# A change to a kernel

A Trainium2 kernel in raw Bass. Each change is traced through the code before it is run; then its result is given, and at the end why.

## The inputs

From the reference program:

~~~python
kernel_name = 'mk_early_fusion_d1_tok_img1024_r4_10bf60'
~~~

The reference program's inputs, by name, type and shape:

~~~text
x: float32 [32, 256, 64, 2]
txt: float32 [32, 77, 256]
L0_tok_log_dt: float32 [256]
L0_tok_inv_A_real: float32 [256, 64]
L0_tok_A_imag: float32 [256, 64]
L0_tok_B_ri: float32 [256, 64, 2]
L0_attn_w_attn: float32 [256, 768]
L0_attn_b_attn: float32 [768]
L0_attn_w_proj: float32 [256, 256]
L0_attn_b_proj: float32 [256]
L0_ffn_ln_g: float32 [256]
L0_ffn_ln_b: float32 [256]
L0_ffn_bn_g: float32 [256]
L0_ffn_bn_b: float32 [256]
L0_ffn_bn_mean: float32 [256]
L0_ffn_bn_var: float32 [256]
L0_ffn_Wr: float32 [256, 8]
L0_ffn_br: float32 [8]
L0_ffn_W_down: float32 [8, 256, 64]
L0_ffn_b_down: float32 [8, 64]
L0_ffn_W_up: float32 [8, 64, 256]
L0_ffn_b_up: float32 [8, 256]
~~~

## The kernel

This version passes the check below. Parts that the changes do not touch are left out, as marked.

~~~python
import concourse.bass as bass
from concourse import mybir
from collections import namedtuple
from contextlib import ExitStack
F32 = mybir.dt.float32
F16 = mybir.dt.float16
BF16 = mybir.dt.bfloat16
U32 = mybir.dt.uint32
ALU = mybir.AluOpType
ACT = mybir.ActivationFunctionType
AX = mybir.AxisListType
P = 128
BATCH, HK, NS, D = 32, 256, 64, 256
TXT = 77
SEQ = HK + TXT
SEQP = 3 * P
HEADS, DH = 16, 16
# ... lines 18 to 23 stand in the diff
HPC = 16
CHUNKS = HP // HPC
LV = 128
SQUARINGS = 7
QT = [(0, TXT), (TXT, TXT + P), (TXT + P, SEQ)]
KT = [(0, 0), (P, P), (2 * P, 2 * P)]
W0, W1, W2 = SEQ, SEQ - P, SEQ - 2 * P
def build_tokens(nc, x, log_dt, inv_a, a_imag, b_ri, scratch):
    x_v = x.rearrange("c (h q) n r -> c h (q n r)", q=2)
    scr_v = scratch.rearrange("c (h q) l -> q c h l", q=2)
    ctx = ExitStack()
    with ctx:
        def sb(name, shape, dt=F32):
            return ctx.enter_context(nc.sbuf_tensor(name, shape, dt))
        def sem(name):
            return ctx.enter_context(nc.semaphore(name))
# ... lines 40 to 64 left out
        tp = ctx.enter_context(nc.psum_tensor("tp", [P, 2, 512], F32))
        kp = [[ctx.enter_context(nc.psum_tensor(f"kp{q}{s}", [P, 4, LV], F32)) for s in range(2)] for q in range(2)]
# ... lines 67 to 89 left out
        LINKS = 1 + 4 * SQUARINGS
# ... lines 91 to 102 left out
        with nc.Block() as block:
            @block.sync
            def _(sp):
# ... lines 106 to 130 left out
            def _(pool):
# ... lines 132 to 134 left out
                pool.affine_select(out=ident[:], in_=ident[:], compare_op=ALU.not_equal, fill=1.0, base=0,
                                   pattern=[[-1, P]], channel_multiplier=1).then_inc(ident_set, 1)
# ... lines 137 to 160 left out
            def _(act):
# ... lines 162 to 172 left out
                def body(k, m, q):
# ... lines 174 to 177 left out
                    for g in range(4):
                        act.wait_ge(k_ready, 4 * k + g + 1)
                        for par in range(2):
                            rows = slice(64 * par, 64 * par + 64)
# ... lines 182 to 184 left out
            def _(dve):
                n = [0]
                def step(ins):
# ... lines 188 to 234 left out
                def body(k, m, q):
                    hs = bass.ds(HPC * k, HPC)
                    base = LINKS * k
# ... lines 238 to 243 left out
                    for s in range(SQUARINGS):
# ... lines 245 to 256 left out
                        ins = dve.tensor_tensor(hi, hi, tmp, ALU.add)
# ... lines 258 to 267 left out
            def _(pe):
                pe.wait_ge(ident_set, 2)
                pe.wait_ge(pre_ready, 4)
                for j in range(4):
                    ins = pe.transpose(tp[:, 0, P * j:P * j + P], pre[:, j].rearrange("p q n -> p (q n)"), ident[:])
# ... lines 273 to 275 left out
                def turn_c(k, m, q):
# ... lines 277 to 279 left out
                    for ri in range(2):
                        for t in range(4):
                            src = xin[q][:, t, :].rearrange("p (f r) -> p r f", r=2)[:, ri, :]
                            ins = pe.transpose(tp[:, ri, P * t:P * t + P], src, ident[:])
                    ins.then_inc(ct_ready, 1)
                turn_c(0, 0, 0)
                def body(k, m, q):
# ... lines 287 to 290 left out
                    for g in range(4):
                        if not (isinstance(k, int) and k == 0 and g < 2):
                            pe.wait_ge(k_taken, 8 * k + 2 * g - 2)
                        pe.sem_inc(pe_passed, 1)
                        for h in range(4 * g, 4 * g + 4):
                            for par in range(2):
                                rows = slice(64 * par, 64 * par + 64)
                                for ri in range(2):
                                    ins = pe.matmul(kp[par][g % 2][rows, h % 4, :],
                                                    a[q][rows, ri, h, :, :].rearrange("p i c -> p (i c)"),
                                                    v[q][rows, ri, h, :], start=ri == 0, stop=ri == 1)
# ... lines 302 to 317 stand in the diff
def batch(m, e):
    return Batch(2 * m + e, m + e // 2, e % 2)
def live(b):
    return not isinstance(b.at, int) or 0 <= b.at < BATCH
# ... lines 322 to 329 left out
def need(eng, sem, count):
    if not isinstance(count, int) or count > 0:
# ... lines 332 to 343 stand in the diff
            k += len(SLICES)
# ... lines 345 to 353 stand in the diff
    with ctx:
        def sb(name, shape, dt=F32):
            return ctx.enter_context(nc.sbuf_tensor(name, shape, dt))
        def sem(name):
            return ctx.enter_context(nc.semaphore(name))
# ... lines 359 to 371 stand in the diff
        lng = sb("lng", [P, CD])
        lnb = sb("lnb", [P, CD])
        bng = sb("bng", [P, CD])
        bnb = sb("bnb", [P, CD])
        bnm = sb("bnm", [P, CD])
        bnv = sb("bnv", [P, CD])
        bns = sb("bns", [P, CD])
        bnt = sb("bnt", [P, CD])
        h = sb("h", [P, 3, D])
        stats = sb("stats", [P, 3, 6])
        mv = sb("mv", [P, 3, 2])
# ... lines 383 to 395 stand in the diff
        on = sb("on", [P, 3, D])
        ont = sb("ont", [P, CD, SEQ])
        res = sb("res", [P, 3, D])
        h2 = sb("h2", [P, 3, D])
        stats2 = sb("stats2", [P, 3, 6])
# ... lines 401 to 403 left out
        zn = sb("zn", [P, 3, D])
        zt = sb("zt", [P, CD, SEQ])
        zsum = sb("zsum", [P, CD])
        zb = sb("zb", [P, CD])
# ... lines 408 to 414 left out
        wd = sb("wd", [P, CD, HID])
        wu = sb("wu", [HID + 1, D])
        bd = sb("bd", [HID, 1])
        hid = sb("hid", [HID + 1, SEQ])
# ... lines 419 to 432 stand in the diff
        var_ready = sem("var_ready")
        rstd_ready = sem("rstd_ready")
# ... lines 435 to 448 stand in the diff
        stats2_ready = sem("stats2_ready")
        mv2_ready = sem("mv2_ready")
# ... lines 451 to 458 left out
        esum_ready = sem("esum_ready")
        gate_ready = sem("gate_ready")
# ... lines 461 to 467 stand in the diff
                col = "(c p) -> p c"
# ... lines 469 to 475 stand in the diff
                sp.dma_start(brt[:], b_r.unsqueeze(0).broadcast_to([P, EXPERTS])).then_inc(weights_in, 16)
                for dst, src in ((lng, ln_g), (lnb, ln_b), (bng, bn_g), (bnb, bn_b), (bnm, bn_mean), (bnv, bn_var)):
                    sp.dma_start(dst[:], src.rearrange(col, p=P), allow_slow_non_contiguous=True).then_inc(weights_in, 16)
                sp.wait_ge(pool_set, NEED_POOL)
                sp.wait_ge(dve_set, 1)
# ... lines 481 to 483 left out
                def body(m, e):
# ... lines 485 to 489 left out
                        sp.sem_inc(passed["sp"], 1)
                        load(h, b, h_in)
                    b = batch(m, e - 1)
                    if live(b):
                        need(sp, taken["pr2"], b.at)
                        sp.sem_inc(passed["sp"], 1)
                        load(res, b, res_in)
                    b = batch(m, e - 2)
                    if live(b):
                        sp.wait_ge(topi_ready, b.at + 1)
                        sp.sem_inc(passed["sp"], 1)
                        x = sp.value_load(topi[0:1, 0:1], min_val=0, max_val=EXPERTS - 1)
                        one = bass.ds(x, 1)
                        sp.dma_start(wd[:], w_down[one, :, :].rearrange("e (c p) f -> p (e c) f", p=P)).then_inc(expert_in, 16)
# ... lines 504 to 509 stand in the diff
                        sp.dma_start(o[:, 0:HK, :].rearrange("b (t p) l -> p (b t) l", p=P), ob[:, 0:2, :]).then_inc(stored, 16)
                        sp.dma_start(o[:, HK:SEQ, :].rearrange("b p l -> p b l"), ob[0:TXT, 2:3, :]).then_inc(stored, 16)
                iterations(sp, body)
                sp.wait_ge(stored, 32 * BATCH)
            @block.gpsimd
            def _(pool):
# ... lines 516 to 541 stand in the diff
                    pool.sem_inc(passed["pool"], 1)
                    pool.tensor_scalar(var[:], src[:, :, 1], scale, eps, ALU.mult, ALU.add).then_inc(mid, 1)
                    pool.wait_ge(mid, b.at + 1)
                    pool.sem_inc(passed["pool"], 1)
                    pool.tensor_tensor(rstd[:], var[:], minus_half[:, 0:3], ALU.pow).then_inc(ready, 1)
                def body(m, e):
                    now = batch(m, e)
                    for j in range(JOBS):
                        if live(now):
                            p = pr[j % PSLOTS]
# ... lines 552 to 554 left out
                            for ap, pat in ((p[:, 0:2, 0:P], two),
                                            (p[:, 2, :].rearrange("p (a c) -> p a c", c=W1)[:, :, 0:P], two),
                                            (p[:, 0:2, W0:W0 + W2], [[0, 2], [1, W2]])):
                                pool.affine_select(out=ap, in_=ap, compare_op=ALU.is_ge, fill=0.0, base=0,
                                                   pattern=pat, channel_multiplier=-1).then_inc(causal, 1)
                        b = batch(m, e - 1)
                        if j == 3 and live(b):
                            pool.wait_ge(res_in, 32 * b.at + 32)
                            pool.sem_inc(passed["pool"], 1)
                            pool.tensor_tensor(res[:], res[:], bp[:].unsqueeze(1).broadcast_to([P, 3, D]), ALU.add).then_inc(res_ready, 1)
                        if j == 5 and live(batch(m, e + 2)):
                            power(mv, 1.0, EPS, var1, rstd1, batch(m, e + 2), mv_ready, var_ready, rstd_ready)
                        if j == 6 and live(b):
                            power(mv2, 1.0 + EPS, EPS * EPS, var2, rstd2, b, mv2_ready, var2_ready, rstd2_ready)
                power(mv, 1.0, EPS, var1, rstd1, batch(0, 0), mv_ready, var_ready, rstd_ready)
                iterations(pool, body)
            @block.scalar
            def _(act):
# ... lines 573 to 629 stand in the diff
                dve.memset(h[:, 2, :], 0.0)
                dve.memset(res[:, 2, :], 0.0)
                dve.memset(h2[:, 2, :], 0.0)
                dve.memset(on[:, 2, :], 0.0).then_inc(setup_done, 1)
                dve.wait_ge(setup_done, 1)
# ... lines 635 to 650 stand in the diff
                    dve.wait_ge(ready, 3 * b.at + 3)
                    dve.sem_inc(passed["dve"], 1)
                    for t in range(3):
                        dve.bn_aggr(mean_var[:, t, :], stat[:, t, :]).then_inc(done, 1)
                def normalise(dst, src, mean_var, rstd, b, got, done):
                    dve.wait_ge(got, b.at + 1)
                    dve.sem_inc(passed["dve"], 1)
                    for t in range(3):
                        dve.tensor_scalar(dst[:, t, :], src[:, t, :], mean_var[:, t, 0:1], rstd[:, t:t + 1],
                                          ALU.subtract, ALU.mult).then_inc(done, 1)
                def first_norm_stats(b):
# ... lines 662 to 676 stand in the diff
                        dve.tensor_tensor(v[b.par][:, 0:2, :, 0:DH], db[:].rearrange("p (t h d) -> p t h d", t=2, d=DH),
                                          bv[:].unsqueeze(1).broadcast_to([P, 2, HEADS, DH]), ALU.add).then_inc(taken[name], 1)
                    elif name == "v2":
                        dve.wait_ge(made[name], b.at + 1)
                        dve.tensor_tensor(v[b.par][0:TXT, 2, :, 0:DH], db[0:TXT, 0:D].rearrange("p (h d) -> p h d", d=DH),
                                          bv[0:TXT], ALU.add).then_inc(taken[name], 1)
                    elif name in ("ot0", "ot1", "ot2"):
                        t = int(name[2])
                        n = TXT if t == 2 else P
                        o = db[0:n, :].rearrange("p (h d) -> p h d", d=2 * DH)
                        dve.wait_ge(made[name], b.at + 1)
                        dve.reciprocal(rden[0:n, :], o[:, :, DH]).then_inc(rden_ready, 1)
                        dve.wait_ge(rden_ready, 3 * b.at + t + 1)
                        dve.tensor_tensor(on[0:n, t, :].rearrange("p (h d) -> p h d", d=DH), o[:, :, 0:DH],
                                          rden[0:n, :].unsqueeze(2).broadcast_to([n, HEADS, DH]), ALU.mult).then_inc(taken[name], 1)
                    elif name == "pr01":
                        dve.wait_ge(res_ready, b.at + 1)
                        dve.wait_ge(made[name], b.at + 1)
                        dve.tensor_tensor(h2[:, 0:2, :], db[:].rearrange("p (t n) -> p t n", t=2), res[:, 0:2, :],
                                          ALU.add).then_inc(taken[name], 1)
                    elif name == "pr2":
                        dve.wait_ge(made[name], b.at + 1)
                        dve.tensor_tensor(h2[0:TXT, 2, :], db[0:TXT, 0:D], res[0:TXT, 2, :], ALU.add).then_inc(taken[name], 1)
                        dve.wait_ge(taken["pr01"], b.at + 1)
                        dve.wait_ge(taken["pr2"], b.at + 1)
                        statistics(h2, stats2, mv2, b, stats2_ready, mv2_ready)
                    elif name == "rt":
                        dve.wait_ge(made[name], b.at + 1)
# ... lines 705 to 711 left out
                        dve.tensor_scalar(shifted[:], logit[:], top[:, 0:1], None, ALU.subtract).then_inc(shifted_ready, 1)
                    elif name == "fu01":
                        dve.wait_ge(made[name], b.at + 1)
                        need(dve, stored, 32 * b.at)
                        dve.scalar_tensor_tensor(ob[:, 0:2, :], db[:].rearrange("p (t n) -> p t n", t=2), gate[:], h2[:, 0:2, :],
                                                 ALU.mult, ALU.add).then_inc(taken[name], 1)
                    elif name == "fu2":
                        dve.wait_ge(made[name], b.at + 1)
# ... lines 720 to 756 stand in the diff
                            dve.reciprocal(gate[:], esum[:]).then_inc(gate_ready, 1)
                        if j == 2 and live(b):
                            dve.wait_ge(gate_ready, b.at + 1)
                            dve.sem_inc(passed["dve"], 1)
                        b = batch(m, e + 2)
                        if j == 4 and live(b):
                            first_norm_stats(b)
                        if j == 6 and live(b):
# ... lines 765 to 768 left out
                        if j == 7 and live(b):
# ... lines 770 to 772 left out
                            dve.tensor_tensor(zb[:], zb[:], bnt[:], ALU.add).then_inc(zb_ready, 1)
                first_norm_stats(batch(0, 0))
                normalise(xn, h, mv, rstd1, batch(0, 0), rstd_ready, xn_ready)
                iterations(dve, body)
            @block.tensor
            def _(pe):
                pe.wait_ge(pool_set, NEED_POOL)
                pe.wait_ge(dve_set, 1)
# ... lines 781 to 786 stand in the diff
                        c = int(name[2])
                        pe.wait_ge(xn_ready, 3 * b.at + 3)
                        for t in range(3):
# ... lines 790 to 803 stand in the diff
                        for t, (q0, q1) in enumerate(QT):
                            n = q1 - q0
# ... lines 806 to 812 stand in the diff
                        c = int(name[2])
                        for t in range(3):
                            k = tile(t)
# ... lines 816 to 821 stand in the diff
                                ins = pe.matmul(db[0:k.stop - k.start, D * n:D * n + D], ont[:, c, k], wp[:, c, :],
                                                start=c == 0, stop=c == CD - 1)
                    elif name in ("zt0", "zt1"):
                        c = int(name[2])
                        pe.wait_ge(zn_ready, 3 * b.at + 3)
                        for t in range(3):
                            k = tile(t)
                            n = k.stop - k.start
                            ins = pe.transpose(db[:, k], zn[0:n, t, P * c:P * c + P], ident[0:n, 0:n])
                    elif name == "rt":
                        pe.wait_ge(zb_ready, b.at + 1)
                        for c in range(CD):
                            ins = pe.matmul(db[:, 0:EXPERTS], zb[:, c:c + 1].broadcast_to([P, P]), wrt[:, c, :],
# ... lines 835 to 903 stand in the diff
        'L0_ffn_bn_b', 'L0_ffn_bn_mean', 'L0_ffn_bn_var', 'L0_ffn_Wr', 'L0_ffn_br', 'L0_ffn_W_down',
# ... lines 905 to 923 left out
~~~

## The check

Each version is built for the chip and then run in the instruction-level simulator with its race detector on. The run must end, and the outputs must be finite and agree with the reference within bounds. A version can fail by a data race, a semaphore race, a deadlock, NaN or inf, wrong values, a read of memory that it has not written, or a refusal by the build. The simulator fills memory that was never written with NaN and refuses most reads of bytes that still belong to an earlier tile.

## Change 1, to the kernel above

~~~diff
--- before.py
+++ after.py
@@ -18,6 +18,7 @@
 EXPERTS, HID = 8, 64
 EPS = 1e-5
 CD = D // P
+HR = 4 * DH
 MASKED = -30000.0
 EULER = 2.718281828459045
 HP = HK // 2
@@ -302,16 +303,18 @@
                         ins.then_inc(k_ready, 1)
                 chunks(pe, body)
 STEPS = [
-    [("xt0", 1), ("xt1", 1), ("rt", -2)],
-    [("q0", 1), ("k0", 1), ("q1", 1)],
-    [("k1", 1), ("fd", -2), ("v01", 1)],
-    [("fu01", -2), ("nm1", 0), ("fu2", -2)],
-    [("v2", 1), ("ot0", -1), ("ot1", -1)],
-    [("ot2", -1), ("ox0", -1), ("ox1", -1)],
-    [("pr01", -1), ("pr2", -1)],
-    [("nm0", 1), ("zt0", -1), ("zt1", -1)],
+    ["st0", ("xt0", 1, 0), "st1", ("xt1", 1, 1), "sc", ("rt", -2, 0), ("pv3", -1, 1)],
+    ["st0", ("q0", 1, 0), "st1", ("k0", 1, 1), "sc", ("q1", 1, 0)],
+    ["st0", ("k1", 1, 1), "st1", ("fd", -2, 0), "sc", ("pv0", 0, 1)],
+    ["st0", ("nm1", 0, 1), "st1", ("fu01", -2, 0), "sc", ("fu2", -2, 1)],
+    ["st0", ("ot0", -1, 0), "st1", ("ot1", -1, 1), "sc", ("ot2", -1, 0), ("pv1", 0, 1)],
+    ["st0", ("ox0", -1, 0), "st1", ("ox1", -1, 1), "sc", ("pr01", -1, 0), ("pr2", -1, 1)],
+    ["st0", "st1", ("v01", 1, 0), "sc", ("pv2", 0, 1)],
+    ["st0", ("nm0", 1, 0), "st1", ("v2", 1, 1), "sc", ("zt0", -1, 0), ("zt1", -1, 1)],
 ]
-SLICES = [s for step in STEPS for s in step]
+SLICES = [x for step in STEPS for x in step if not isinstance(x, str)]
+ACT_TAKES = ("xt0", "xt1", "q0", "q1", "k0", "k1", "nm0", "nm1", "ox0", "ox1", "zt0", "zt1", "rt", "fd",
+             "pv0", "pv1", "pv2", "pv3")
 JOBS = 8
 PSLOTS = 4
 Batch = namedtuple("Batch", "at half par")
@@ -332,12 +335,9 @@
         eng.wait_ge(sem, count)
 def score_job(m, e, j):
     return (batch(m, e + 1), j - 3) if j >= 3 else (batch(m, e), j + 5)
-def pv_group(m, e, j):
-    if j % 2:
-        return None
-    b, g = (batch(m, e - 1), 3) if j == 0 else (batch(m, e), j // 2 - 1)
-    return (b, g) if live(b) else None
-def slice_before(m, e, k):
+def slice_before(m, e, name):
+    k = [x[0] for x in SLICES].index(name)
+    bank = SLICES[k][2]
     while True:
         k -= 1
         if k < 0:
@@ -345,9 +345,9 @@
             e -= 1
         if e < -1 and isinstance(m, int):
             return None
-        name, d = SLICES[k]
-        if live(batch(m, e + d)):
-            return name, batch(m, e + d)
+        other, d, its = SLICES[k]
+        if its == bank and live(batch(m, e + d)):
+            return other, batch(m, e + d)
 def build_layer(nc, scratch, txt, w_attn, b_attn, w_proj, b_proj, ln_g, ln_b, bn_g, bn_b, bn_mean, bn_var,
                 w_r, b_r, w_down, b_down, w_up, b_up, out):
     ctx = ExitStack()
@@ -359,13 +359,15 @@
         ident = sb("ident", [P, P])
         ident16 = sb("ident16", [P, P], BF16)
         later = sb("later", [P, P], BF16)
-        pick = sb("pick", [P, 8, P], BF16)
         minus_half = sb("minus_half", [P, 4])
-        halves = sb("halves", [P, 8])
+        band = sb("band", [P, 8])
+        band2 = sb("band2", [P, 4])
         wa = sb("wa", [P, CD, 3 * D])
         wp = sb("wp", [P, CD, D])
         wrt = sb("wrt", [P, CD, EXPERTS])
-        bqk = sb("bqk", [P, 4])
+        bqk = sb("bqk", [HR, 8])
+        wah = sb("wah", [P, CD, 3 * D], F16)
+        wal = sb("wal", [P, CD, 3 * D], F16)
         bv = sb("bv", [P, HEADS, DH])
         bp = sb("bp", [P, D])
         brt = sb("brt", [P, EXPERTS])
@@ -383,13 +385,16 @@
         var1 = sb("var1", [P, 3])
         rstd1 = sb("rstd1", [P, 3])
         xn = sb("xn", [P, 3, D])
-        xnt = sb("xnt", [P, CD, SEQ])
-        qs = [sb(f"qs{q}", [P, CD, 2, SEQ], F16) for q in range(2)]
-        ks = sb("ks", [P, CD, 2, SEQ], F16)
-        km = [sb(f"km{q}", [P, HEADS, 2, SEQP], F16) for q in range(2)]
+        xh = sb("xh", [P, CD, SEQ], F16)
+        xl = sb("xl", [P, CD, SEQ], F16)
+        qa = [sb(f"qa{q}", [P, 4, SEQ], F16) for q in range(2)]
+        qb = [sb(f"qb{q}", [P, 4, SEQ], F16) for q in range(2)]
+        kh = sb("kh", [P, 4, SEQ], F16)
+        kl = sb("kl", [HR, 4, SEQ], F16)
+        ka = [sb(f"ka{q}", [P, HEADS, SEQP], F16) for q in range(2)]
+        kb = [sb(f"kb{q}", [P, HEADS, SEQP], F16) for q in range(2)]
         v = [sb(f"v{q}", [P, 3, HEADS, 2 * DH]) for q in range(2)]
         mx = [sb(f"mx{u}", [P, 3, P]) for u in range(2)]
-        nmt = [sb(f"nmt{u}", [P, SEQ], BF16) for u in range(2)]
         pr = [sb(f"pr{s}", [P, 3, W0 + W2]) for s in range(PSLOTS)]
         ot = [sb(f"ot{q}", [P, 4, SEQ]) for q in range(2)]
         rden = sb("rden", [P, HEADS])
@@ -419,14 +424,14 @@
         ob = sb("ob", [P, 3, D])
         st = ctx.enter_context(nc.psum_tensor("st", [P, 3, 512], F32))
         sc = ctx.enter_context(nc.psum_tensor("sc", [P, 3, 512], F32))
-        otp = ctx.enter_context(nc.psum_tensor("otp", [P, 512], F32))
-        db = ctx.enter_context(nc.psum_tensor("db", [P, 512], F32))
+        banks = [ctx.enter_context(nc.psum_tensor(f"shared{q}", [P, 512], F32)) for q in range(2)]
+        bank_of = {n: banks[q] for n, _, q in SLICES}
         weights_in = sem("weights_in")
         pool_set = sem("pool_set")
         dve_set = sem("dve_set")
         setup_done = sem("setup_done")
-        made = {n: sem(f"made_{n}") for n, _ in SLICES}
-        taken = {n: sem(f"taken_{n}") for n, _ in SLICES}
+        made = {n: sem(f"made_{n}") for n, _, _ in SLICES}
+        taken = {n: sem(f"taken_{n}") for n, _, _ in SLICES}
         h_in = sem("h_in")
         stats_ready = sem("stats_ready")
         mv_ready = sem("mv_ready")
@@ -435,14 +440,16 @@
         xn_ready = sem("xn_ready")
         qh_ready = sem("qh_ready")
         kh_ready = sem("kh_ready")
+        xh_ready = sem("xh_ready")
+        nm_half = sem("nm_half")
+        kh_twice = sem("kh_twice")
+        qh_twice = sem("qh_twice")
         km_ready = sem("km_ready")
         sc_ready = sem("sc_ready")
         mx_ready = sem("mx_ready")
         st_ready = sem("st_ready")
         exp_done = sem("exp_done")
         causal = sem("causal")
-        pv_done = sem("pv_done")
-        ot_taken = sem("ot_taken")
         rden_ready = sem("rden_ready")
         res_in = sem("res_in")
         res_ready = sem("res_ready")
@@ -461,7 +468,7 @@
         expert_in = sem("expert_in")
         stored = sem("stored")
         passed = {n: sem(f"passed_{n}") for n in ("sp", "pool", "dve", "pe")}
-        NEED_POOL = 14
+        NEED_POOL = 15
         with nc.Block() as block:
             @block.sync
             def _(sp):
@@ -469,7 +476,7 @@
                 sp.dma_start(wa[:], w_attn.rearrange("(c p) n -> p c n", p=P)).then_inc(weights_in, 16)
                 sp.dma_start(wp[:], w_proj.rearrange("(c p) n -> p c n", p=P)).then_inc(weights_in, 16)
                 sp.dma_start(wrt[:], w_r.rearrange("(c p) n -> p c n", p=P)).then_inc(weights_in, 16)
-                sp.dma_start(bqk[:], b_attn[0:2 * D].rearrange(col, p=P), allow_slow_non_contiguous=True).then_inc(weights_in, 16)
+                sp.dma_start(bqk[:], b_attn[0:2 * D].rearrange("(c r) -> r c", r=HR), allow_slow_non_contiguous=True).then_inc(weights_in, 16)
                 sp.dma_start(bv[:].rearrange("p h d -> p (h d)"),
                              b_attn[2 * D:3 * D].unsqueeze(0).broadcast_to([P, D])).then_inc(weights_in, 16)
                 sp.dma_start(bp[:], b_proj.unsqueeze(0).broadcast_to([P, D])).then_inc(weights_in, 16)
@@ -504,6 +511,17 @@
                         sp.dma_start(bd[:], b_down[one, :].rearrange("e f -> f e"), allow_slow_non_contiguous=True).then_inc(expert_in, 16)
                         sp.dma_start(wu[0:HID, :], w_up[one, :, :].rearrange("e f d -> (e f) d")).then_inc(expert_in, 16)
                         sp.dma_start(wu[HID:HID + 1, :], b_up[one, :]).then_inc(expert_in, 16)
+                    nxt = batch(m, e + 1)
+                    if live(nxt):
+                        for c in range(2):
+                            sp.wait_ge(kh_ready, 4 * nxt.at + 2 * c + 2)
+                            sp.sem_inc(passed["sp"], 1)
+                            sp.dma_start(kh[HR:P, 2 * c:2 * c + 2, :], kh[0:HR, 2 * c:2 * c + 2, :]).then_inc(kh_twice, 16)
+                            if c == 0:
+                                sp.wait_ge(qh_ready, 4 * nxt.at + 4)
+                                sp.sem_inc(passed["sp"], 1)
+                                sp.dma_start(qb[nxt.par][0:HR], qa[nxt.par][0:HR]).then_inc(qh_twice, 16)
+                    if live(b):
                         sp.wait_ge(taken["fu2"], b.at + 1)
                         sp.sem_inc(passed["sp"], 1)
                         o = out[bass.ds(b.at, 1), :, :]
@@ -516,26 +534,32 @@
                 pool.memset(ident[:], 0.0).then_inc(pool_set, 1)
                 pool.memset(ident16[:], 0.0).then_inc(pool_set, 1)
                 pool.memset(later[:], 0.0).then_inc(pool_set, 1)
-                pool.memset(pick[:], 1.0).then_inc(pool_set, 1)
                 pool.memset(minus_half[:], -0.5).then_inc(pool_set, 1)
-                pool.memset(halves[:], 1.0).then_inc(pool_set, 1)
+                pool.memset(band[:], 1.0).then_inc(pool_set, 1)
+                pool.wait_ge(pool_set, 5)
+                pool.memset(kb[0][HR:P], 1.0).then_inc(pool_set, 1)
                 pool.wait_ge(pool_set, 6)
                 for t in (ident, ident16):
                     pool.affine_select(out=t[:], in_=t[:], compare_op=ALU.not_equal, fill=1.0, base=0,
                                        pattern=[[-1, P]], channel_multiplier=1).then_inc(pool_set, 1)
                 pool.affine_select(out=later[:], in_=later[:], compare_op=ALU.is_ge, fill=MASKED, base=0,
                                    pattern=[[-1, P]], channel_multiplier=1).then_inc(pool_set, 1)
-                pool.affine_select(out=pick[:], in_=pick[:], compare_op=ALU.is_equal, fill=0.0, base=0,
-                                   pattern=[[-1, 8], [0, P]], channel_multiplier=1).then_inc(pool_set, 1)
-                pool.affine_select(out=halves[:], in_=halves[:], compare_op=ALU.is_ge, fill=0.0, base=0,
+                for q in range(2):
+                    pool.wait_ge(pool_set, 9 + q)
+                    rows = kb[1 - q][HR:P].rearrange("p (c r) k -> p c r k", r=4)
+                    src = kb[0][HR:P].rearrange("p (c r) k -> p c r k", r=4)
+                    pool.affine_select(out=rows, in_=src, compare_op=ALU.is_equal, fill=0.0, base=0,
+                                       pattern=[[0, 4], [-1, 4], [0, SEQP]], channel_multiplier=1).then_inc(pool_set, 1)
+                pool.wait_ge(pool_set, 11)
+                pool.affine_select(out=band[:], in_=band[:], compare_op=ALU.is_ge, fill=0.0, base=0,
                                    pattern=[[-DH, 8]], channel_multiplier=1).then_inc(pool_set, 1)
-                pool.wait_ge(pool_set, 11)
-                pool.affine_select(out=halves[:], in_=halves[:], compare_op=ALU.is_ge, fill=0.0, base=DH - 1,
+                pool.wait_ge(pool_set, 12)
+                pool.affine_select(out=band[:], in_=band[:], compare_op=ALU.is_ge, fill=0.0, base=DH - 1,
                                    pattern=[[DH, 8]], channel_multiplier=-1).then_inc(pool_set, 1)
                 pool.wait_ge(dve_set, 1)
                 pool.wait_ge(weights_in, 13 * 16)
                 pool.tensor_scalar(bns[:], bnv[:], 1.0, EPS, ALU.mult, ALU.add).then_inc(pool_set, 1)
-                pool.wait_ge(pool_set, 13)
+                pool.wait_ge(pool_set, 14)
                 pool.tensor_tensor(bns[:], bns[:], minus_half[:, 0:CD], ALU.pow).then_inc(pool_set, 1)
                 def power(src, scale, eps, var, rstd, b, got, mid, ready):
                     pool.wait_ge(got, 3 * b.at + 3)
@@ -573,57 +597,57 @@
                 act.wait_ge(dve_set, 1)
                 act.wait_ge(pool_set, NEED_POOL)
                 def take(name, b):
+                    db = bank_of[name]
+                    act.wait_ge(made[name], b.at + 1)
                     if name in ("xt0", "xt1"):
-                        act.wait_ge(made[name], b.at + 1)
-                        act.copy(xnt[:, int(name[2]), :], db[:, 0:SEQ]).then_inc(taken[name], 1)
+                        act.copy(xh[:, int(name[2]), :], db[:, 0:SEQ]).then_inc(xh_ready, 1)
                     elif name in ("q0", "q1"):
-                        c = int(name[1])
-                        act.wait_ge(made[name], b.at + 1)
-                        act.activation(qs[b.par][:, c, 0, :], db[:, 0:SEQ], ACT.Identity, bias=bqk[:, c:c + 1]).then_inc(qh_ready, 1)
+                        for c in (2 * int(name[1]), 2 * int(name[1]) + 1):
+                            act.activation(qa[b.par][0:HR, c, :], db[HR * (c % 2):HR * (c % 2) + HR, 0:SEQ], ACT.Identity,
+                                           bias=bqk[:, c:c + 1]).then_inc(qh_ready, 1)
                     elif name in ("k0", "k1"):
-                        c = int(name[1])
-                        act.wait_ge(made[name], b.at + 1)
-                        need(act, km_ready, HEADS * b.at)
-                        act.activation(ks[:, c, 0, :], db[:, 0:SEQ], ACT.Identity, bias=bqk[:, 2 + c:3 + c]).then_inc(kh_ready, 1)
+                        need(act, km_ready, 2 * HEADS * b.at)
+                        for c in (2 * int(name[1]), 2 * int(name[1]) + 1):
+                            act.activation(kh[0:HR, c, :], db[HR * (c % 2):HR * (c % 2) + HR, 0:SEQ], ACT.Identity,
+                                           bias=bqk[:, 4 + c:5 + c]).then_inc(kh_ready, 1)
                     elif name in ("nm0", "nm1"):
-                        act.wait_ge(made[name], b.at + 1)
-                        act.mul(nmt[int(name[2])][:], db[:, 0:SEQ], -1.0).then_inc(taken[name], 1)
+                        c = 2 * int(name[2])
+                        act.mul(qb[b.par][HR:HR + 32, c, :], db[HR:HR + 32, 0:SEQ], -1.0).then_inc(nm_half, 1)
+                        act.mul(qb[b.par][HR:HR + 32, c + 1, :], db[HR + 32:P, 0:SEQ], -1.0).then_inc(taken[name], 1)
                     elif name in ("ox0", "ox1"):
-                        act.wait_ge(made[name], b.at + 1)
                         act.copy(ont[:, int(name[2]), :], db[:, 0:SEQ]).then_inc(taken[name], 1)
                     elif name in ("zt0", "zt1"):
                         c = int(name[2])
-                        act.wait_ge(made[name], b.at + 1)
                         act.activation(zt[:, c, :], db[:, 0:SEQ], ACT.Identity, bias=lnb[:, c:c + 1], scale=lng[:, c:c + 1],
                                        accum_out=zsum[:, c:c + 1]).then_inc(taken[name], 1)
                     elif name == "rt":
                         act.wait_ge(shifted_ready, b.at + 1)
                         act.activation(expd[:], shifted[:], ACT.Exp, accum_out=esum[:]).then_inc(esum_ready, 1)
                     elif name == "fd":
-                        act.wait_ge(made[name], b.at + 1)
                         act.activation(hid[0:HID, :], db[0:HID, 0:SEQ], ACT.Relu, bias=bd[:]).then_inc(taken[name], 1)
+                    elif name[0:2] == "pv":
+                        act.copy(ot[b.par][:, int(name[2]), :], db[:, 0:SEQ]).then_inc(taken[name], 1)
+                def exps(b, j):
+                    p = pr[j % PSLOTS]
+                    act.wait_ge(st_ready, JOBS * b.at + j + 1)
+                    need(act, made[f"pv{(j - 4) % JOBS // 2}"], b.at + (1 if j >= 4 else 0))
+                    act.activation(p[:, 0:2, :], st[:, 0:2, 0:W0 + W2], ACT.Exp).then_inc(exp_done, 1)
+                    act.activation(p[:, 2, :], st[:, 2, 0:2 * W1], ACT.Exp).then_inc(exp_done, 1)
                 def body(m, e):
-                    now = batch(m, e)
                     for j in range(JOBS):
-                        slices = [(n, batch(m, e + d)) for n, d in STEPS[j] if live(batch(m, e + d))]
-                        if live(now):
-                            p = pr[j % PSLOTS]
-                            act.wait_ge(st_ready, JOBS * now.at + j + 1)
-                            need(act, pv_done, 4 * now.at + j // 2 - 1)
-                            act.activation(p[:, 0:2, :], st[:, 0:2, 0:W0 + W2], ACT.Exp).then_inc(exp_done, 1)
-                            act.activation(p[:, 2, :], st[:, 2, 0:2 * W1], ACT.Exp).then_inc(exp_done, 1)
-                        for n, b in slices:
-                            take(n, b)
-                        g = pv_group(m, e, j)
-                        if g is not None:
-                            b, g = g
-                            act.wait_ge(pv_done, 4 * b.at + g + 1)
-                            act.copy(ot[b.par][:, g, :], otp[:, 0:SEQ]).then_inc(ot_taken, 1)
+                        for item in STEPS[j]:
+                            if item == "st1" and live(batch(m, e)):
+                                exps(batch(m, e), j)
+                            elif not isinstance(item, str) and live(batch(m, e + item[1])):
+                                if item[0] in ACT_TAKES:
+                                    take(item[0], batch(m, e + item[1]))
                 iterations(act, body)
             @block.vector
             def _(dve):
                 for q in range(2):
-                    dve.memset(km[q][:], 0.0)
+                    dve.memset(ka[q][:], 0.0)
+                    dve.memset(kb[q][0:HR], 0.0)
+                    dve.memset(qb[q][:], 0.0)
                     dve.memset(v[q][:], 0.0)
                     dve.memset(mx[q][:], 0.0)
                 dve.memset(hid[HID:HID + 1, :], 1.0)
@@ -635,16 +659,21 @@
                 for q in range(2):
                     dve.memset(v[q][:, :, :, DH:DH + 1], 1.0)
                 dve.wait_ge(weights_in, 13 * 16)
-                dve.tensor_scalar(bqk[:, 0:2], bqk[:, 0:2], 0.25, None, ALU.mult)
-                dve.tensor_scalar(wa[:, :, 0:D], wa[:, :, 0:D], 0.25, None, ALU.mult).then_inc(dve_set, 1)
+                dve.tensor_scalar(bqk[:, 0:4], bqk[:, 0:4], 0.25, None, ALU.mult)
+                dve.tensor_scalar(wa[:, :, 0:D], wa[:, :, 0:D], 0.25, None, ALU.mult).then_inc(setup_done, 1)
+                dve.wait_ge(setup_done, 2)
+                dve.tensor_copy(wah[:], wa[:]).then_inc(setup_done, 1)
+                dve.wait_ge(setup_done, 3)
+                dve.tensor_tensor(wal[:], wa[:], wah[:], ALU.subtract).then_inc(dve_set, 1)
                 dve.wait_ge(pool_set, NEED_POOL)
+                dve.tensor_tensor(band2[:], band[:, 0:4], band[:, 4:8], ALU.add)
                 dve.tensor_tensor(bns[:], bns[:], bng[:], ALU.mult).then_inc(setup_done, 1)
-                dve.wait_ge(setup_done, 2)
+                dve.wait_ge(setup_done, 4)
                 dve.tensor_tensor(bnt[:], bns[:], bnm[:], ALU.mult).then_inc(setup_done, 1)
-                dve.wait_ge(setup_done, 3)
+                dve.wait_ge(setup_done, 5)
                 dve.tensor_tensor(bnt[:], bnb[:], bnt[:], ALU.subtract)
                 dve.tensor_scalar(bns[:], bns[:], 1.0 / SEQ, None, ALU.mult).then_inc(setup_done, 1)
-                dve.wait_ge(setup_done, 4)
+                dve.wait_ge(setup_done, 6)
                 def statistics(src, stat, mean_var, b, ready, done):
                     for t in range(3):
                         dve.bn_stats(stat[:, t, :], src[:, t, :]).then_inc(ready, 1)
@@ -662,15 +691,24 @@
                     dve.wait_ge(h_in, 32 * b.at + 32)
                     statistics(h, stats, mv, b, stats_ready, mv_ready)
                 def take(name, b):
-                    if name in ("q0", "q1"):
-                        c = int(name[1])
-                        dve.wait_ge(qh_ready, 2 * b.at + c + 1)
-                        dve.scalar_tensor_tensor(qs[b.par][:, c, 1, :], db[:, 0:SEQ], bqk[:, c:c + 1], qs[b.par][:, c, 0, :],
-                                                 ALU.add, ALU.subtract).then_inc(taken[name], 1)
+                    db = bank_of[name]
+                    if name in ("xt0", "xt1"):
+                        c = int(name[2])
+                        dve.wait_ge(xh_ready, 2 * b.at + c + 1)
+                        dve.tensor_tensor(xl[:, c, :], db[:, 0:SEQ], xh[:, c, :], ALU.subtract).then_inc(taken[name], 1)
+                    elif name in ("q0", "q1"):
+                        c = 2 * int(name[1])
+                        dve.wait_ge(qh_ready, 4 * b.at + c + 2)
+                        dve.scalar_tensor_tensor(qa[b.par][HR:P, c, :], db[0:HR, 0:SEQ], bqk[:, c:c + 1], qa[b.par][0:HR, c, :],
+                                                 ALU.add, ALU.subtract)
+                        dve.scalar_tensor_tensor(qa[b.par][HR:P, c + 1, :], db[HR:P, 0:SEQ], bqk[:, c + 1:c + 2],
+                                                 qa[b.par][0:HR, c + 1, :], ALU.add, ALU.subtract).then_inc(taken[name], 1)
                     elif name in ("k0", "k1"):
-                        c = int(name[1])
-                        dve.wait_ge(kh_ready, 2 * b.at + c + 1)
-                        dve.scalar_tensor_tensor(ks[:, c, 1, :], db[:, 0:SEQ], bqk[:, 2 + c:3 + c], ks[:, c, 0, :],
+                        c = 2 * int(name[1])
+                        dve.wait_ge(kh_ready, 4 * b.at + c + 2)
+                        dve.scalar_tensor_tensor(kl[:, c, :], db[0:HR, 0:SEQ], bqk[:, 4 + c:5 + c], kh[0:HR, c, :],
+                                                 ALU.add, ALU.subtract)
+                        dve.scalar_tensor_tensor(kl[:, c + 1, :], db[HR:P, 0:SEQ], bqk[:, 5 + c:6 + c], kh[0:HR, c + 1, :],
                                                  ALU.add, ALU.subtract).then_inc(taken[name], 1)
                     elif name == "v01":
                         dve.wait_ge(made[name], b.at + 1)
@@ -720,37 +758,37 @@
                         dve.scalar_tensor_tensor(ob[0:TXT, 2, :], db[0:TXT, 0:D], gate[0:TXT], h2[0:TXT, 2, :],
                                                  ALU.mult, ALU.add).then_inc(taken[name], 1)
                 def keys_of_head(b, hd):
-                    c, r = hd // 8, hd % 8
-                    rows = slice(32 * (r // 2), 32 * (r // 2) + 32)
-                    if r == 0:
-                        dve.wait_ge(taken[f"k{c}"], b.at + 1)
-                    dve.tensor_scalar(km[b.par][rows, hd, :, 0:SEQ], ks[rows, c, :, :], halves[rows, r:r + 1], None,
+                    c, r = hd // 4, hd % 4
+                    if hd % 8 == 0:
+                        dve.wait_ge(taken[f"k{hd // 8}"], b.at + 1)
+                        dve.wait_ge(kh_twice, 32 * b.at + 2 * hd + 16)
+                    dve.tensor_scalar(ka[b.par][:, hd, 0:SEQ], kh[:, c, :], band2[:, r:r + 1], None, ALU.mult).then_inc(km_ready, 1)
+                    dve.tensor_scalar(kb[b.par][0:HR, hd, 0:SEQ], kl[:, c, :], band2[0:HR, r:r + 1], None,
                                       ALU.mult).then_inc(km_ready, 1)
                 def maxima(m, e, j):
                     b, jb = score_job(m, e, j)
                     if not live(b):
                         return
-                    c = 2 * (jb % 4)
+                    c = HR + 32 * (jb % 4 // 2) + 2 * (jb % 2)
                     rows = mx[jb // 4]
                     dve.wait_ge(sc_ready, JOBS * b.at + jb + 1)
                     dve.reduce_max(rows[:, 2, c:c + 2], sc[:, 0:2, 0:W0], AX.X).then_inc(mx_ready, 1)
                     dve.reduce_max(rows[0:TXT, 0, c:c + 2], sc[0:TXT, 0:2, W0:W0 + W2], AX.X).then_inc(mx_ready, 1)
                     dve.reduce_max(rows[:, 1, c:c + 2], sc[:, 2, 0:2 * W1].rearrange("p (a c) -> p a c", a=2),
                                    AX.X).then_inc(mx_ready, 1)
+                spread = {2: (0,), 3: (1,), 4: (2, 3), 5: (4,), 6: (5,), 7: (6, 7)}
                 def body(m, e):
                     for j in range(JOBS):
-                        slices = [(n, batch(m, e + d)) for n, d in STEPS[j]]
-                        for k, (n, b) in enumerate(slices):
-                            if k == 2:
+                        for item in STEPS[j]:
+                            if item == "sc":
                                 maxima(m, e, j)
-                            if live(b):
-                                take(n, b)
+                            elif not isinstance(item, str) and live(batch(m, e + item[1])):
+                                take(item[0], batch(m, e + item[1]))
                         b = batch(m, e + 1)
-                        if live(b) and 2 <= j <= 5:
-                            for hd in range(4 * (j - 2), 4 * (j - 2) + 4):
-                                keys_of_head(b, hd)
-                        if len(slices) < 3:
-                            maxima(m, e, j)
+                        if live(b):
+                            for pair in spread.get(j, ()):
+                                keys_of_head(b, 2 * pair)
+                                keys_of_head(b, 2 * pair + 1)
                         b = batch(m, e - 2)
                         if j == 1 and live(b):
                             dve.wait_ge(esum_ready, b.at + 1)
@@ -781,6 +819,7 @@
                 def tile(t):
                     return slice(P * t, min(P * t + P, SEQ))
                 def make(name, b, before):
+                    db = bank_of[name]
                     if before is not None:
                         pe.wait_ge(taken[before[0]], before[1].at + 1)
                     if name in ("xt0", "xt1"):
@@ -790,14 +829,18 @@
                             ins = pe.transpose(db[:, P * t:P * t + P], xn[:, t, P * c:P * c + P], ident[:])
                     elif name in ("q0", "q1", "k0", "k1"):
                         col = (D if name[0] == "k" else 0) + P * int(name[1])
+                        pe.wait_ge(taken["xt1"], b.at + 1)
                         for c in range(CD):
-                            ins = pe.matmul(db[:, 0:SEQ], wa[:, c, col:col + P], xnt[:, c, :], start=c == 0, stop=c == CD - 1)
+                            for n, (w, x) in enumerate(((wah, xh), (wah, xl), (wal, xh))):
+                                ins = pe.matmul(db[:, 0:SEQ], w[:, c, col:col + P], x[:, c, :],
+                                                start=c + n == 0, stop=c * n == 2)
                     elif name in ("v01", "v2"):
                         for n, t in enumerate((0, 1) if name == "v01" else (2,)):
                             k = tile(t)
                             for c in range(CD):
-                                ins = pe.matmul(db[0:k.stop - k.start, D * n:D * n + D], xnt[:, c, k], wa[:, c, 2 * D:3 * D],
-                                                start=c == 0, stop=c == CD - 1)
+                                for i, (x, w) in enumerate(((xh, wah), (xh, wal), (xl, wah))):
+                                    ins = pe.matmul(db[0:k.stop - k.start, D * n:D * n + D], x[:, c, k], w[:, c, 2 * D:3 * D],
+                                                    start=c + i == 0, stop=c * i == 2)
                     elif name in ("nm0", "nm1"):
                         u = int(name[2])
                         pe.wait_ge(mx_ready, 3 * (JOBS * b.at + 4 * u + 4))
@@ -806,7 +849,7 @@
                             ins = pe.transpose(db[:, q0:q1], mx[u][0:n, t, :], ident[0:n, 0:n])
                     elif name in ("ot0", "ot1", "ot2"):
                         k = tile(int(name[2]))
-                        pe.wait_ge(ot_taken, 4 * b.at + 4)
+                        pe.wait_ge(taken["pv3"], b.at + 1)
                         for g in range(4):
                             ins = pe.transpose(db[0:k.stop - k.start, P * g:P * g + P], ot[b.par][:, g, k], ident[:])
                     elif name in ("ox0", "ox1"):
@@ -816,6 +859,7 @@
                             n = k.stop - k.start
                             ins = pe.transpose(db[:, k], on[0:n, t, P * c:P * c + P], ident[0:n, 0:n])
                     elif name in ("pr01", "pr2"):
+                        pe.wait_ge(taken["ox1"], b.at + 1)
                         for n, t in enumerate((0, 1) if name == "pr01" else (2,)):
                             k = tile(t)
                             for c in range(CD):
@@ -835,69 +879,64 @@
                                             start=c == 0, stop=c == CD - 1)
                     elif name == "fd":
                         pe.wait_ge(expert_in, 64 * b.at + 64)
+                        pe.wait_ge(taken["zt1"], b.at + 1)
                         for c in range(CD):
                             ins = pe.matmul(db[0:HID, 0:SEQ], wd[:, c, :], zt[:, c, :], start=c == 0, stop=c == CD - 1)
                     elif name in ("fu01", "fu2"):
                         for n, t in enumerate((0, 1) if name == "fu01" else (2,)):
                             k = tile(t)
                             ins = pe.matmul(db[0:k.stop - k.start, D * n:D * n + D], hid[:, k], wu[:], start=True, stop=True)
+                    elif name[0:2] == "pv":
+                        g = int(name[2])
+                        if g == 0:
+                            pe.wait_ge(taken["v2"], b.at + 1)
+                        pe.wait_ge(causal, 3 * (JOBS * b.at + 2 * g + 2))
+                        pe.sem_inc(passed["pe"], 1)
+                        for n, (_, q0) in enumerate(KT):
+                            for a in range(4):
+                                p = pr[(2 * g + a // 2) % PSLOTS]
+                                aa = a % 2
+                                src = (p[:, aa, 0:W0], p[:, 2, W1 * aa:W1 * aa + W1], p[:, aa, W0:W0 + W2])[n]
+                                ins = pe.matmul(db[32 * a:32 * a + 32, q0:SEQ], v[b.par][:, n, 4 * g + a, :], src,
+                                                start=n == 0, stop=n == 2)
                     ins.then_inc(made[name], 1)
                 def scores_t(b, j, a):
                     hd = 2 * j + a
-                    c = hd // 8
+                    c = hd // 4
                     if a == 0:
                         if j % 4 == 0:
                             pe.wait_ge(taken[f"nm{j // 4}"], b.at + 1)
+                            pe.wait_ge(qh_twice, 16 * b.at + 16)
                         need(pe, exp_done, 2 * (JOBS * b.at + j))
                     for (k0, q0), o in zip(KT, (st[:, a, 0:W0], st[:, 2, W1 * a:W1 * a + W1], st[:, a, W0:W0 + W2])):
-                        pe.matmul(o, pick[:, hd % 8, :], nmt[c][:, q0:SEQ], start=True, stop=False)
-                        for kp, qp in ((0, 0), (0, 1), (1, 0)):
-                            ins = pe.matmul(o, km[b.par][:, hd, kp, k0:k0 + P], qs[b.par][:, c, qp, q0:SEQ],
-                                            start=False, stop=kp == 1)
+                        pe.matmul(o, ka[b.par][:, hd, k0:k0 + P], qa[b.par][:, c, q0:SEQ], start=True, stop=False)
+                        ins = pe.matmul(o, kb[b.par][:, hd, k0:k0 + P], qb[b.par][:, c, q0:SEQ], start=False, stop=True)
                     if a == 1:
                         ins.then_inc(st_ready, 1)
                 def scores(b, j):
-                    pe.wait_ge(km_ready, HEADS * b.at + 2 * j + 2)
+                    pe.wait_ge(km_ready, 2 * HEADS * b.at + 4 * j + 4)
                     need(pe, mx_ready, 3 * (JOBS * b.at + j))
                     for a in range(2):
                         hd = 2 * j + a
                         for (q0, q1), o in zip(QT, (sc[0:TXT, a, W0:W0 + W2], sc[:, 2, W1 * a:W1 * a + W1], sc[:, a, 0:W0])):
                             n = q1 - q0
                             pe.matmul(o[:, q0:q1], ident16[:, 0:n], later[:, 0:n], start=True, stop=False, skip_group_check=True)
-                            ins = pe.matmul(o, qs[b.par][:, hd // 8, 0, q0:q1], km[b.par][:, hd, 0, 0:q1],
+                            ins = pe.matmul(o, qa[b.par][:, hd // 4, q0:q1], ka[b.par][:, hd, 0:q1],
                                             start=False, stop=True, skip_group_check=True)
                     ins.then_inc(sc_ready, 1)
-                def values(b, g):
-                    pe.wait_ge(causal, 3 * (JOBS * b.at + 2 * g + 2))
-                    need(pe, ot_taken, 4 * b.at + g)
-                    pe.sem_inc(passed["pe"], 1)
-                    for n, (_, q0) in enumerate(KT):
-                        for a in range(4):
-                            p = pr[(2 * g + a // 2) % PSLOTS]
-                            aa = a % 2
-                            src = (p[:, aa, 0:W0], p[:, 2, W1 * aa:W1 * aa + W1], p[:, aa, W0:W0 + W2])[n]
-                            ins = pe.matmul(otp[32 * a:32 * a + 32, q0:SEQ], v[b.par][:, n, 4 * g + a, :], src,
-                                            start=n == 0, stop=n == 2)
-                    ins.then_inc(pv_done, 1)
                 def body(m, e):
                     now = batch(m, e)
                     for j in range(JOBS):
-                        at = sum(len(s) for s in STEPS[:j])
-                        for k in range(3):
-                            if k < 2 and live(now):
-                                scores_t(now, j, k)
-                            if k == 2:
+                        for item in STEPS[j]:
+                            if item == "sc":
                                 b, jb = score_job(m, e, j)
                                 if live(b):
                                     scores(b, jb)
-                            if k < len(STEPS[j]):
-                                name, d = STEPS[j][k]
-                                b = batch(m, e + d)
-                                if live(b):
-                                    make(name, b, slice_before(m, e, at + k))
-                        g = pv_group(m, e, j)
-                        if g is not None:
-                            values(*g)
+                            elif isinstance(item, str):
+                                if live(now):
+                                    scores_t(now, j, int(item[2]))
+                            elif live(batch(m, e + item[1])):
+                                make(item[0], batch(m, e + item[1]), slice_before(m, e, item[0]))
                 iterations(pe, body)
 _INS = ['x', 'txt', 'L0_tok_log_dt', 'L0_tok_inv_A_real', 'L0_tok_A_imag', 'L0_tok_B_ri', 'L0_attn_w_attn',
         'L0_attn_b_attn', 'L0_attn_w_proj', 'L0_attn_b_proj', 'L0_ffn_ln_g', 'L0_ffn_ln_b', 'L0_ffn_bn_g',
~~~

### Trace

1. The hunks, in order.
 - `HR = 64` is added. STEPS becomes one ordered list per job with markers "st0", "st1", "sc" and a bank index 0/1 per slice; pv0..pv3 become slices.
 - `pv_group` goes; `slice_before` now searches the previous slice of the same bank.
 - SBUF: `pick`, `halves`, `xnt`, `qs`, `ks`, `km`, `nmt` go; `band`, `band2`, `wah`, `wal`, `xh`, `xl`, `qa`, `qb`, `kh`, `kl`, `ka`, `kb` come; `bqk` becomes [64, 8].
 - PSUM: `otp` and `db` become `banks[0..1]`.
 - Semaphores: `xh_ready`, `nm_half`, `kh_twice`, `qh_twice` come; `pv_done`, `ot_taken` go; NEED_POOL becomes 15.
 - SP gains SBUF-to-SBUF copies; Pool setup, ACT takes, DVE setup and takes, and PE makes and scores are rewritten.

2. Pool counts. Five memsets give 5; the `kb[0][HR:P]` memset gives 6; ident, ident16 and later give 9. The q=0 select waits 9 and writes kb[1] (10); q=1 waits 10 and rewrites kb[0] in place (11). Band selects follow waits 11 and 12 and give 12 and 13; bns gives 14, pow 15. NEED_POOL = 15 agrees. Does q=0 wait for the kb memset? `wait_ge(pool_set, 6)` covers it. DVE clears only `kb[q][0:HR]`, disjoint partitions.

3. The selector in kb. Rows 64..127 hold 1 where p - r == 0, with r = head % 4 and p counted from row 64. So head hd selects row 64 + hd%4 and no row of 68..127. Are the maxima there? `c = HR + 32*(jb%4//2) + 2*(jb%2)`: for u=0, jb 0,1,2,3 give columns 64, 66, 96, 98. After the transpose, bank rows 64..67 hold heads 0..3 and rows 96..99 heads 4..7. ACT puts `db[64:96]` into qb chunk 2u and `db[96:128]` into chunk 2u+1, both at rows 64..95. Head 5 has chunk 1, r 1: row 65 of chunk 1, which is bank row 97, column 96 + 1. This agrees.

4. band. Conditions are p - 16j >= 0 and 16j + 15 - p >= 0, so column j is rows 16j..16j+15. `band2 = band[:,0:4] + band[:,4:8]` keeps rows 16r.. and 64+16r... ka holds kh masked in both halves; qa holds high q above and low q below. The ka·qa product is kh·(qh+ql), and kb·qb rows 0..63 give kl·qh through the qb copy. Is `band2` finished before `keys_of_head` reads it? It has no increment, but bns follows on the same DVE queue with increment 4 and waits 4, 5, 6 follow; four later DVE instructions complete. The passing code relied on the same form for `bnt` before its last waited increment, and the VectorE queue is strict FIFO per the Trainium skill's PSUM page.

5. setup_done: memsets 1; the wa scale 2; wah 3; the bns chain 4, 5, 6. The bqk scale has no increment of its own but precedes the wa scale. `dve_set` rises at wal, after the scale. SP and PE wait dve_set 1. Pool's bns waits dve_set 1, and DVE then waits 15: no cycle, since dve_set is raised before that wait.

6. Dual-quadrant operands. In q: `qa[HR:P]` = db (PSUM, 0) with `bqk` and `qa[0:HR]` (SBUF, 0); output starts at 64. Only one tensor input lies in SBUF, and the pointer scalar starts at 0 with it. For chunk c+1 `db[64:128]` is PSUM while SBUF inputs start at 0; different memories. ACT reading `db[64:128]` to `qa[0:64]` shifts partitions by 64, with 64 channels from 64 and 0. `db[HR+32:P]` starts at 96 with 32 rows and writes to 64. All starts are quadrant-aligned.

7. bqk layout: b_attn[0:512] as (c r) -> r c, r=64 gives [64, 8]; q chunks 0..3, k chunks 4..7. `bqk[:,4+c]` agrees. DMA count of weights is unchanged at 13*16.

8. PSUM banks: st 3, sc 3, two shared = 8 of 8. In the token stage tensors belong to the other ExitStack. Each slice is at most 512 fp32 wide.

9. SBUF sum per partition, in bytes. wa 6144, wp 2048, wah and wal 3072 each, wrt 64. h, xn, on, res, h2, zn, ob: 3072 each, 21504. xh, xl: 2*333*2 = 1332 each. qa, qb: 4*333*2 = 2664, four of them 10656. kh, kl 2664 each. ka, kb: 16*384*2 = 12288, four of them 49152. v: 3*16*32*4 = 6144, two 12288. mx 1536 twice. pr: 3*(333+77)*4 = 4920... W1 is 205, so W0+W2 = 410 = 2*W1; four slots 19680. ot 4*333*4 = 5328, two 10656. ont, zt 2664 each. The sum is near 160 KB, below the roughly 208 KiB usable.

10. Accumulation flags. q: `start=c+n==0`, `stop=c*n==2` ends at c=1, n=2. v: `c+i==0`, `c*i==2`, same. pv: n=0 starts in each of four 32-row quadrants and covers 0..333 first, then q0 128 and 256. Column tiles sit at 32a, and the zero region is per quadrant. v01 has two groups in one bank, column-disjoint and sequential, the second start only clearing bits of a finished group.

11. Bank reuse. `make` waits `taken[before]` of the same bank. Which engine increments taken? xt: DVE after waiting xh_ready; q, k: DVE after ACT; nm: ACT's second mul after the first in FIFO; pv: ACT; rt: in the omitted DVE lines. Is an ACT read of q still in flight when PE overwrites? DVE waits qh_ready 4at+c+2, covering both ACT reads. ACT and DVE reads of the same bank are thereby serialised. For nm, `nm_half` is incremented and never waited on; harmless, as ACT completes in order.
 The `slice_before` index lookup uses `name` uniquely. With `batch(m, e+d)`, wrap decrements e by one and adds len(SLICES); this agrees.

12. Live slices order across engines. PE order in step 0: st0, xt0, st1, xt1, sc, rt, pv3. ACT: xt0, exps at "st1", xt1, rt, pv3. PE's st1 needs no xt taken. pv3 of batch b-1 waits causal 3*(8b'+8), job 7's exps of the previous trip. exps job j reuses slot j%4 and waits made pv((j-4)%8//2): j=0 -> pv2 at b.at, meaning pv2 of the previous batch (made count b.at); j=2 -> pv3 of the previous batch; j=4 -> pv0 at b+1; j=6 -> pv1. pv0 in step 2, pv1 in step 4, pv2 in step 6, pv3 next step 0. j=0 exps after pv2 of step 6: satisfied. j=4: pv0 issued at the end of step 2. No cycle. Pool's causal for pv2 needs jobs 4, 5: done by step 5.

13. SP waits. In body(m,e) SP loads h for a batch, res for b-1, the experts, then the kh/qh copies for batch e+1, then stores e-2. The h load comes first and belongs to e+2 or so. res waits taken pr2 of the previous batch. topi_ready for e-2 comes from rt in step 0, and the expert DMA is needed by fd in step 2. kh c=0 needs k0 in step 1 and kh_ready 4at+2; qh needs q1. Then c=1 needs k1 in step 2. DVE keys at j=2 wait kh_twice 32at+16; hd=8 at j=4 (pair 4 at j=5) waits 32at+32. Is kh_twice shared by two DMAs? The first wait, 32at+16, may be met by increments of DMA c=1 only if both are in flight. Between them stands no SP wait on kh_twice. SP issues c=0, then the qb copy, then waits kh_ready 4at+4 and issues c=1. kh_ready 4at+4 follows ACT's k1 take, whose make waits for bank 0's previous slice, q1's take; nothing there waits on the c=0 DMA. DVE's wait at 16 stands in step 2 after k1's take, so both DMAs can be in flight and each adds 16 in parts. The Trainium skill's DMA page states that with two DMAs in flight on one semaphore an intermediate count does not tell which has landed.

14. Is that met before another ordering? DVE waits `kh_twice >= 32*at+16` for hd 0 and reads `kh[:, 0, :]`, whose rows 64..127 come from DMA c=0. DVE's own queue position: hd 0 follows fd and pv0 in step 2. ACT's k1 take raises kh_ready to 4at+4 with no dependence on DVE's wait, so the c=1 copy can be issued before the c=0 copy has completed. Partial increments of the two may meet 16, which different increments can satisfy. Other shared DMA semaphores (h_in, res_in, weights_in) wait for the full total of all outstanding DMAs: h_in 32at+32, weights 13*16, expert 64. This one waits half of a pair. Nothing orders c=1 after c=0.

15. qh_twice: one DMA per batch, waited 16at+16. Does the qb copy overwrite rows still read? qb[par] of two batches earlier: its score reads precede. The kh rewrite by the next batch's k0 waits km_ready 32*at; keys read kh and kl before it. These hold.

16. Weighing. The numbers, layout, flags and bank handover agree. The weak place is `kh_twice`: the half-pair wait at `32 * b.at + 2 * hd + 16` with hd=0 while the second copy has no wait on the first. The detector should report a wait that different increments can meet, already at the prologue batch. The forecast is a semaphore race.

Verdict before the run: it fails with a semaphore race (chance of passing: 27 in 100).

### Result

The version failed with a semaphore race.

~~~text
SemaphoreRace: DVE (I-3439) waits for semaphore $193 kh_twice >= 16, which can be met by SP (I-1632) (incremented it to 16) and also by SP (I-1638) (incremented it to 32): on hardware the wait may pass after either.
~~~

## Trying a fix

Steps 13 and 14 found it: the DVE wait is head 0's `kh_twice >= 16`, SP I-1632 is likely the `c == 0` copy and I-1638 the `c == 1` copy. A repair can order the second copy after the first one's full count; a wait on SP does so.

~~~diff
--- before.py
+++ after.py
@@ -516,4 +516,6 @@
                         for c in range(2):
                             sp.wait_ge(kh_ready, 4 * nxt.at + 2 * c + 2)
+                            if c == 1:
+                                sp.wait_ge(kh_twice, 32 * nxt.at + 16)
                             sp.sem_inc(passed["sp"], 1)
                             sp.dma_start(kh[HR:P, 2 * c:2 * c + 2, :], kh[0:HR, 2 * c:2 * c + 2, :]).then_inc(kh_twice, 16)
~~~

The copy that raises `kh_twice` to 32 is now issued after SP has seen 16, so its increments follow all that head 0's wait counts. The next batch's first copy follows `km_ready`, and so both DVE waits. SP waits only on a copy already issued, so no cycle appears, and no semaphore or buffer is added. The risk is a second fault, in the rewritten handovers or the numbers, which this early race hid. Chance of passing: 76 in 100.

The patched version failed with a data race.

~~~text
RaceCondition: Single-core race (core 0)
WRITE(rden) without proper synchronization with prior op READ(rden) which is DVE instruction #489, but this WRITE is only synchronized with DVE instructions through #488.
Prior Instruction I-3674 : DVE TensorTensor wait:S[rden_ready]>=1 out=[dt.float32@on_set:[[768, 128], [1, 256]]] in=[dt.float32@shared0_set:[[512, 128], [32, 16], [1, 16]], dt.float32@rden_set:[[16, 128], [1, 16], [0, 16]]] op=AluOpType.mult  update:S[taken_ot0]++1
Current Instruction I-3676 : DVE Reciprocal wait:S[made_ot1]>=1 out=[dt.float32@rden_set:[[16, 128], [1, 16]]] in=[dt.float32@shared1_set+16:[[512, 128], [32, 16]]]  update:S[rden_ready]++1
~~~

### A second try, on top of the first

The `kh_twice` fault is gone; a fault it hid now shows. Reciprocal I-3676 of `ot1` overwrites `rden`, while TensorTensor I-3674 of `ot0`, DVE #489, may still read it; the write is ordered only through #488. With one `db`, `slice_before` made PE wait `taken["ot0"]` before making `ot1`, so `made_ot1` covered the read. Change 1's STEPS put `ot0` and `ot2` in bank 0 and `ot1` in bank 1, so `make` waits on an earlier bank 1 slice. `ot2` has the same slip: its bank predecessor is `ot0`, so nothing covers the `ot1` read. `ot0` of the next batch is safe, since `ox0` waits for `taken["ot2"]`. The repair can order each overwrite after the previous read. A wait on DVE in front of `reciprocal` does so for both and leaves the banks alone.

~~~diff
--- before.py
+++ after.py
@@ -726,4 +726,6 @@
                         o = db[0:n, :].rearrange("p (h d) -> p h d", d=2 * DH)
                         dve.wait_ge(made[name], b.at + 1)
+                        if t > 0:
+                            dve.wait_ge(taken[f"ot{t - 1}"], b.at + 1)
                         dve.reciprocal(rden[0:n, :], o[:, :, DH]).then_inc(rden_ready, 1)
                         dve.wait_ge(rden_ready, 3 * b.at + t + 1)
~~~

Each `taken` count is raised by the multiply that reads `rden`, earlier in DVE's own queue, so the wait covers the read and cannot close a cycle. The next increment of that semaphore comes a batch later, behind the wait. In the printed lines `h2`, `kl`, `mx`, `gate` and `zsum` keep an ordering path across the two banks. The risk is a further lost ordering in left-out lines, such as the router's, or wrong numbers, neither reached so far. Chance of passing: 77 in 100.

The patched version passed the check.

The patched version's pass confirms both orderings, in the simulator only, as it was not run on a chip. The patch cures both faults. It gives up the overlap of the two `kh` copies and that of an `ot` reciprocal with the multiply before it; separate `rden` columns per `t` would spare the latter. "In the printed lines" is false for `zsum`, whose DVE reader is left out: a guess.

## Why change 1 failed

DVE's own take of k1 precedes head 0's wait and needs `kh_ready` at 4, the same count that releases the second copy. Both copies can then be in flight.

The deciding rule comes from the Trainium skill's DMA page: a DMA's 16 arrives in single increments from up to 16 engines, so with two in flight a count of 16 does not show which copy landed. Before the change there was no such copy: DVE built `km` from `ks`, behind `taken`.

The second fault's rule comes from its message. An overwrite must be ordered behind every earlier read of the same bytes, and a wait reaches only as far as the instructions whose completion it implies, even within one engine. Each slice used to wait for the one just before it, and that protected `rden`.

A chip could be harmed by the first fault: DVE could read rows 64 to 127 of `kh` before they land. That page reports such stale reads on trn2. No chip run of this kernel was made, so whether the second fault would harm a chip is open.

The trace in hindsight. The forecast was right, and for a true cause. Steps 13 and 14 decided it. The trace missed the second fault: step 16 is false in "bank handover agree", since the two banks no longer ordered the `rden` reads, and step 11 did not look at the `ot` slices.

Step 13 is false in "its make waits for bank 0's previous slice, q1's take": k1 is `("k1", 1, 1)`, in bank 1, whose previous slice is k0. The race stands either way. Step 13 is also false in "hd=8 at j=4": `spread` puts pair 4, heads 8 and 9, at j = 5, as the step's own bracket says.

Step 14 is false in "hd 0 follows fd and pv0 in step 2": DVE's `take` has no branch for either, so on DVE head 0 follows k1's take and `maxima`.

Step 13's "belongs to e+2 or so" guesses at left-out lines. The patched version's pass settles such doubts for the simulator only.

To carry over. When several DMA copies share one semaphore, check each wait for less than the full total: unless every copy that the wait does not count is ordered after the wait, or after the increments that the wait counts, give each copy its own semaphore. When a change splits one shared bank into two, look for scratch tensors whose reuse only the old bank's handover had ordered.
